# Rebalancing of the projection, operand-splitting and attention stages across ScalarE, VectorE and TensorE, with new semaphores and PSUM placement

A Trainium2 kernel in raw Bass, reviewed for correctness before it was run.

## The reference

~~~python
import numpy as np
import jax
import jax.numpy as jnp
def _softmax(x, axis=-1):
    return jax.nn.softmax(x, axis=axis)
def _gelu(x):
    return jax.nn.gelu(x, approximate=True)
def _silu(x):
    return jax.nn.silu(x)
def _sigmoid(x):
    return jax.nn.sigmoid(x)
def _layernorm(x, axis=-1, eps=1e-05):
    m = jnp.mean(x, axis=axis, keepdims=True)
    v = jnp.var(x, axis=axis, keepdims=True)
    return (x - m) / jnp.sqrt(v + eps)
def _scatter_add(tgt, idx, src, axis=0):
    return tgt.at[idx].add(src)
def _segment_sum(src, seg, n):
    return jax.ops.segment_sum(src, seg, n)
kernel_name = 'mk_conv_seq_d1_conv_nhwc256_r4_55cb96'
def setup_inputs(seed: int=0):
    np.random.seed(seed)
    _w = jnp.asarray
    def _rec_inputs():
        import jax
        import jax.numpy as jnp
        _gk = jax.random.key(seed)
        x = 7.22e-05 + 1 * jax.random.normal(jax.random.fold_in(_gk, 1), (8, 16, 16, 64), jnp.float32)
        return x
    x = _rec_inputs()
    def _L0_conv_setup():
        import jax, jax.numpy as jnp
        import numpy as np
        def _l2n(v, eps=1e-12):
            return v / (jnp.linalg.norm(v) + eps)
        def _sn(W, u):
            v = _l2n(W.T @ u)
            u_new = _l2n(W @ v)
            v = jax.lax.stop_gradient(v)
            u_new = jax.lax.stop_gradient(u_new)
            sigma = u_new @ (W @ v)
            return W / sigma
        def _conv1x1(x, W, b, u):
            return jnp.einsum('bhwc,cd->bhwd', x, _sn(W, u)) + b
        key = jax.random.key(seed)
        ks = jax.random.split(key, 14)
        B, H, W, C = (8, 16, 16, 64)
        Cq = C // 8
        s = lambda fan_in: 1.0 / np.sqrt(fan_in)
        return {'x': jax.random.normal(ks[0], (B, H, W, C), jnp.float32), 'Wf': jax.random.normal(ks[1], (C, Cq), jnp.float32) * s(C), 'bf': jnp.zeros((Cq,), jnp.float32), 'uf': jax.random.normal(ks[2], (C,), jnp.float32), 'Wg': jax.random.normal(ks[3], (C, Cq), jnp.float32) * s(C), 'bg': jnp.zeros((Cq,), jnp.float32), 'ug': jax.random.normal(ks[4], (C,), jnp.float32), 'Wh': jax.random.normal(ks[5], (C, C), jnp.float32) * s(C), 'bh': jnp.zeros((C,), jnp.float32), 'uh': jax.random.normal(ks[6], (C,), jnp.float32), 'Wc': jax.random.normal(ks[7], (C, C), jnp.float32) * s(C), 'bc': jnp.zeros((C,), jnp.float32), 'uc': jax.random.normal(ks[8], (C,), jnp.float32), 'gamma': jnp.float32(0.7)}
    _L0_conv_all = _L0_conv_setup()
    _L0_conv_in = {k: v for k, v in _L0_conv_all.items() if k in ('Wf', 'bf', 'uf', 'Wg', 'bg', 'ug', 'Wh', 'bh', 'uh', 'Wc', 'bc', 'uc', 'gamma')}
    del _L0_conv_all
    return {'x': x, 'L0_conv_Wf': _L0_conv_in['Wf'], 'L0_conv_bf': _L0_conv_in['bf'], 'L0_conv_uf': _L0_conv_in['uf'], 'L0_conv_Wg': _L0_conv_in['Wg'], 'L0_conv_bg': _L0_conv_in['bg'], 'L0_conv_ug': _L0_conv_in['ug'], 'L0_conv_Wh': _L0_conv_in['Wh'], 'L0_conv_bh': _L0_conv_in['bh'], 'L0_conv_uh': _L0_conv_in['uh'], 'L0_conv_Wc': _L0_conv_in['Wc'], 'L0_conv_bc': _L0_conv_in['bc'], 'L0_conv_uc': _L0_conv_in['uc'], 'L0_conv_gamma': _L0_conv_in['gamma']}
def reference(x, L0_conv_Wf, L0_conv_bf, L0_conv_uf, L0_conv_Wg, L0_conv_bg, L0_conv_ug, L0_conv_Wh, L0_conv_bh, L0_conv_uh, L0_conv_Wc, L0_conv_bc, L0_conv_uc, L0_conv_gamma):
    import jax
    import jax.numpy as jnp
    def _L0_conv_ref(x, Wf, bf, uf, Wg, bg, ug, Wh, bh, uh, Wc, bc, uc, gamma):
        import jax, jax.numpy as jnp
        import numpy as np
        def _l2n(v, eps=1e-12):
            return v / (jnp.linalg.norm(v) + eps)
        def _sn(W, u):
            v = _l2n(W.T @ u)
            u_new = _l2n(W @ v)
            v = jax.lax.stop_gradient(v)
            u_new = jax.lax.stop_gradient(u_new)
            sigma = u_new @ (W @ v)
            return W / sigma
        def _conv1x1(x, W, b, u):
            return jnp.einsum('bhwc,cd->bhwd', x, _sn(W, u)) + b
        B, H, W, C = x.shape
        N = H * W
        flat = lambda t: t.reshape(B, N, t.shape[-1])
        f = flat(_conv1x1(x, Wf, bf, uf))
        g = flat(_conv1x1(x, Wg, bg, ug))
        h = flat(_conv1x1(x, Wh, bh, uh))
        s = jnp.einsum('bqd,bkd->bqk', g, f)
        beta = jax.nn.softmax(s, axis=-1)
        o = jnp.einsum('bqk,bkc->bqc', beta, h)
        o = o.reshape(B, H, W, C)
        o = _conv1x1(o, Wc, bc, uc)
        return gamma * o + x
    def _gn(v, G=32, eps=1e-05):
        B_, H_, W_, C_ = v.shape
        g = v.reshape(B_, H_, W_, G, C_ // G)
        m = jnp.mean(g, axis=(1, 2, 4), keepdims=True)
        s = jnp.var(g, axis=(1, 2, 4), keepdims=True)
        return ((g - m) / jnp.sqrt(s + eps)).reshape(v.shape)
    def _ln_c(v, eps=1e-06):
        m = jnp.mean(v, axis=-1, keepdims=True)
        s = jnp.var(v, axis=-1, keepdims=True)
        return (v - m) / jnp.sqrt(s + eps)
    def _ln_t(v, eps=1e-05):
        m = jnp.mean(v, axis=-1, keepdims=True)
        s = jnp.var(v, axis=-1, keepdims=True)
        return (v - m) / jnp.sqrt(s + eps)
    def _to_tokens(v):
        B_, H_, W_, C_ = v.shape
        return v.reshape(B_, H_ * W_, C_)
    def _from_tokens(t, like):
        return t.reshape(like.shape)
    x = _L0_conv_ref(x, L0_conv_Wf, L0_conv_bf, L0_conv_uf, L0_conv_Wg, L0_conv_bg, L0_conv_ug, L0_conv_Wh, L0_conv_bh, L0_conv_uh, L0_conv_Wc, L0_conv_bc, L0_conv_uc, L0_conv_gamma)
    return x
_drawn_inputs = setup_inputs
def setup_inputs(seed=0):
    import zlib
    import numpy as np
    out = dict(_drawn_inputs(seed))
    spreads = {'L0_conv_bf': (0.0, 0.8),
     'L0_conv_bg': (0.0, 0.369),
     'L0_conv_bh': (0.0, 0.1),
     'L0_conv_bc': (0.0, 0.1)}
    factors = {'L0_conv_uh': 3.383, 'L0_conv_uc': 3.322}
    for name, (base, spread) in spreads.items():
        noise = np.random.default_rng([zlib.crc32(name.encode()), seed]).standard_normal(out[name].shape)
        drawn = base * np.exp(spread * noise) if base else spread * noise
        out[name] = jnp.asarray(drawn.astype(out[name].dtype))
    for name, factor in factors.items():
        out[name] = (out[name] * factor).astype(out[name].dtype)
    return out
~~~

## The kernel before

This version passed the check below.

~~~python
from contextlib import ExitStack
import numpy as np
import concourse.bass as bass
from concourse import mybir
P = 128
B, N, C, D = 8, 256, 64, 8
CHUNKS = 2
SETS = B // CHUNKS
PAIRS = SETS // 2
J = N // P
ROWS = P // SETS
BLOCKS = ROWS // D
V1 = C + 1
EPS = 1e-12
F32 = mybir.dt.float32
F32R = mybir.dt.float32r
ALU = mybir.AluOpType
ACT = mybir.ActivationFunctionType
AX_X = mybir.AxisListType.X
COLS = {}
_at = 0
for _name, _n in (("w_fg", D), ("w_hc", C), ("u_fg", 1), ("u_hc", 1), ("norm_rhs", 8), ("half", 2), ("b_h", 1),
                  ("w_g", 2 * ROWS), ("w_f", 2 * ROWS), ("bias_g", 1), ("bias_f", 1), ("neg_level_g", 1),
                  ("neg_level_f", 1), ("gamma", 1), ("w_hT", P), ("b_c", C)):
    COLS[_name] = (_at, _at + _n)
    _at += _n
NCONST = _at
NORM_CONST = COLS["w_g"][0]
def attention(nc, xt, x, consts, out):
    x_tok = x.rearrange("(s c) (p j) f -> c p s (j f)", c=CHUNKS, j=J)
    out_tok = out.rearrange("(s c) (p j) f -> c p s (j f)", c=CHUNKS, j=J)
    with ExitStack() as ctx:
        def sb(name, shape, dt=F32):
            return ctx.enter_context(nc.sbuf_tensor(name, shape, dt))
        def bank(name):
            return ctx.enter_context(nc.psum_tensor(name, [P, 512], F32))
        def sem(name):
            return ctx.enter_context(nc.semaphore(name))
        cst = sb("cst", [P, NCONST])
        x_t = sb("x_t", [P, CHUNKS, PAIRS, N])
        x_sb = sb("x_sb", [P, CHUNKS, SETS, J, C])
        y = sb("y", [P, 2])
        junk = sb("junk", [P, D + C])
        twice_norm = sb("twice_norm", [P, 2, 4])
        root = sb("root", [P, 8])
        recip_root = sb("recip_root", [P, 8])
        newton = sb("newton", [P, 8])
        r_y = sb("r_y", [P, 2, 2])
        r_w = sb("r_w", [P, 2, 2])
        r_w1 = sb("r_w1", [P, 2, 2])
        inv_sigma = sb("inv_sigma", [P, 2, 2])
        v_scale = sb("v_scale", [P, 1])
        bias_row = sb("bias_row", [P, C])
        bias_out = sb("bias_out", [P, C])
        w_v = sb("w_v", [P, 2, C])
        gf = sb("gf", [P, CHUNKS, 2, N])
        gf_hi = sb("gf_hi", [P, CHUNKS, 2, N], F32R)
        g_op = sb("g_op", [P, CHUNKS, N], F32R)
        f_lv = sb("f_lv", [P, CHUNKS, N], F32R)
        f_op = sb("f_op", [P, SETS, CHUNKS, N], F32R)
        ident = sb("ident", [P, P])
        neg_ones = sb("neg_ones", [P, P], F32R)
        v_sb = sb("v_sb", [P, CHUNKS, PAIRS, J, 2, V1])
        row_max = sb("row_max", [P, B, J])
        max_diag = sb("max_diag", [P, 2, J, P], F32R)
        p_t = sb("p_t", [P, 2, J, N])
        r_sum = sb("r_sum", [P, B, J])
        o_sb = sb("o_sb", [P, B, J, C])
        warm = sb("warm", [P, 2], mybir.dt.bfloat16)
        table_out = sb("table_out", [P, 1])
        ps_norm = bank("ps_norm")
        ps_gf = [bank("ps_gf0"), bank("ps_gf1")]
        ps_s = [bank("ps_s0"), bank("ps_s1")]
        ps_st = [bank("ps_st0"), bank("ps_st1")]
        ps_v = bank("ps_v")
        def const(name, lo=0, hi=P):
            a, b = COLS[name]
            return cst[lo:hi, a:b]
        norm_consts_in = sem("norm_consts_in")
        consts_in = sem("consts_in")
        xt_in = [sem("xt_in0"), sem("xt_in1")]
        x_in = [sem("x_in0"), sem("x_in1")]
        warm_set = sem("warm_set")
        zeros_set = sem("zeros_set")
        ident_zero = sem("ident_zero")
        ident_set = sem("ident_set")
        ones_set = sem("ones_set")
        t_ready = sem("t_ready")
        y_ready = sem("y_ready")
        norm_rhs_ready = sem("norm_rhs_ready")
        norms_ready = sem("norms_ready")
        roots_ready = sem("roots_ready")
        sigma_step = sem("sigma_step")
        sigma_ready = sem("sigma_ready")
        v_scale_ready = sem("v_scale_ready")
        bias_step = sem("bias_step")
        bias_ready = sem("bias_ready")
        x_bias_ready = sem("x_bias_ready")
        wv_ready = sem("wv_ready")
        wv_copied = sem("wv_copied")
        gf_ready = sem("gf_ready")
        gf_copied = sem("gf_copied")
        hi_ready = sem("hi_ready")
        g_ready = sem("g_ready")
        f_level_ready = sem("f_level_ready")
        f_ready = sem("f_ready")
        v_ready = sem("v_ready")
        v_copied = sem("v_copied")
        scores_ready = sem("scores_ready")
        max_ready = sem("max_ready")
        diag_ready = sem("diag_ready")
        scores_t_ready = sem("scores_t_ready")
        probs_ready = sem("probs_ready")
        out_ready = sem("out_ready")
        recip_ready = sem("recip_ready")
        scaled = sem("scaled")
        summed = sem("summed")
        last_done = sem("last_done")
        stored = sem("stored")
        block = ctx.enter_context(nc.Block())
        def values(ps):
            return ps[:, :].rearrange("p (a j e f) -> p a j e f", a=PAIRS, j=J, e=2)
        norm_rhs = const("norm_rhs").rearrange("p (n a) -> p n a", n=2)
        squares = ps_norm[:, 256:264]
        def outputs(k):
            return ps_gf[k % 2][:, 0:2 * J * V1].rearrange("p (b j f) -> p b j f", b=2, j=J)
        def output(i, j):
            if i == B - 1:
                return [ps_norm, ps_v][j][:, 0:V1]
            return outputs(i // 2)[:, i % 2, j]
        @block.sync
        def _(sp):
            sp.dma_start(cst[:, 0:NORM_CONST], consts[:, 0:NORM_CONST]).then_inc(norm_consts_in, 16)
            sp.dma_start(cst[:, NORM_CONST:], consts[:, NORM_CONST:]).then_inc(consts_in, 16)
            sp.dma_start(x_t[:, 1], xt[:, 1]).then_inc(xt_in[1], 16)
            for c in range(CHUNKS):
                sp.dma_start(x_sb[:, c].rearrange("p s j f -> p s (j f)"), x_tok[c]).then_inc(x_in[c], 16)
            for k in range(B // 2 - 1):
                c, s = divmod(2 * k, SETS)
                sp.wait_ge(summed, k + 1)
                sp.dma_start(out_tok[c][:, s:s + 2],
                             o_sb[:, 2 * k:2 * k + 2].rearrange("p b j f -> p b (j f)")).then_inc(stored, 16)
            for i in (B - 2, B - 1):
                sp.wait_ge(last_done, J * (i - (B - 2)) + J)
                sp.dma_start(out_tok[i // SETS][:, i % SETS],
                             o_sb[:, i].rearrange("p j f -> p (j f)")).then_inc(stored, 16)
            sp.wait_ge(stored, 16 * (B // 2 + 1))
        @block.gpsimd
        def _(pool):
            pool.memset(ident[:, :], 0.0).then_inc(ident_zero, 1)
            pool.wait_ge(ident_zero, 1)
            pool.affine_select(out=ident[:, :], in_=ident[:, :], compare_op=ALU.not_equal, fill=1.0, base=0,
                               pattern=[[-1, P]], channel_multiplier=1).then_inc(ident_set, 1)
            pool.memset(v_sb[:, :, :, :, :, C:V1], 1.0).then_inc(ones_set, 1)
            pool.wait_ge(bias_ready, 1)
            for c in range(CHUNKS):
                pool.wait_ge(x_in[c], 16)
                xs = x_sb[:, c].rearrange("p s j f -> p (s j) f")
                pool.tensor_tensor(xs, xs, bias_out[:, :].unsqueeze(1).to_broadcast([P, SETS * J, C]),
                                   ALU.add).then_inc(x_bias_ready, 1)
            for k in range(B // 2 - 1):
                c, s = divmod(2 * k, SETS)
                pool.wait_ge(scaled, k + 1)
                pool.wait_ge(x_bias_ready, c + 1)
                pool.tensor_tensor(o_sb[:, 2 * k:2 * k + 2], o_sb[:, 2 * k:2 * k + 2], x_sb[:, c, s:s + 2],
                                   ALU.add).then_inc(summed, 1)
        @block.scalar
        def _(act):
            act.dma_start(x_t[:, 0], xt[:, 0]).then_inc(xt_in[0], 16)
            act.wait_ge(warm_set, 1)
            act.activation(table_out[:, :], warm[:, 0:1], ACT.Sqrt)
            act.wait_ge(wv_ready, 1)
            act.wait_ge(zeros_set, 1)
            for e in range(2):
                act.activation(w_v[C * e:C * e + C, e, :], ps_v[C * e:C * e + C, 0:C], ACT.Copy).then_inc(wv_copied, 1)
            act.wait_ge(norms_ready, 1)
            act.activation(root[:, :], squares, ACT.Sqrt).then_inc(roots_ready, 1)
            act.wait_ge(sigma_ready, 1)
            act.wait_ge(consts_in, 16)
            def project(c):
                act.wait_ge(gf_ready, c + 1)
                for n, (name, w) in enumerate((("bias_g", 1), ("bias_f", 0))):
                    act.activation(gf[:, c, n], ps_gf[c][:, N * n:N * n + N], ACT.Identity, bias=const(name),
                                   scale=inv_sigma[:, 0, w:w + 1]).then_inc(gf_copied, 1)
            def copy_values(c):
                act.wait_ge(v_ready, c + 1)
                act.wait_ge(v_scale_ready, 1)
                act.activation(v_sb[:, c, :, :, :, 0:C], values([ps_v, ps_norm][c]), ACT.Copy,
                               scale=v_scale[:, 0:1]).then_inc(v_copied, 1)
            project(0)
            project(1)
            for i in range(B):
                act.wait_ge(scores_t_ready, i + 1)
                if i >= 2:
                    act.wait_ge(out_ready, J * (i - 1))
                act.activation(p_t[:, i % 2].rearrange("p j n -> p (j n)"), ps_st[i % 2][:, :],
                               ACT.Exp).then_inc(probs_ready, 1)
                if i in (0, 1):
                    copy_values(i)
        @block.vector
        def _(dve):
            dve.memset(warm[:, :], 0.0).then_inc(warm_set, 1)
            dve.memset(w_v[:, :, :], 0.0).then_inc(zeros_set, 1)
            dve.memset(neg_ones[:, :].bitcast(F32), -1.0).then_inc(zeros_set, 1)
            dve.memset(f_op[:, :, :, :].bitcast(F32), 0.0).then_inc(zeros_set, 1)
            dve.wait_ge(t_ready, 1)
            dve.wait_ge(norm_consts_in, 16)
            for n, (name, lo, w) in enumerate((("w_fg", 0, D), ("w_hc", D, C))):
                dve.tensor_tensor_reduce(junk[:, lo:lo + w], ps_norm[:, lo:lo + w], const(name), 1.0, 0.0, ALU.mult,
                                         ALU.add, y[:, n:n + 1]).then_inc(y_ready, 1)
            dve.wait_ge(y_ready, 2)
            dve.tensor_tensor(norm_rhs[:, :, 0:2], const("half").unsqueeze(1).to_broadcast([P, 2, 2]),
                              y[:, :].unsqueeze(2).to_broadcast([P, 2, 2]), ALU.mult).then_inc(norm_rhs_ready, 1)
            dve.wait_ge(roots_ready, 1)
            dve.reciprocal(recip_root[:, :], root[:, :]).then_inc(sigma_step, 1)
            dve.wait_ge(sigma_step, 1)
            dve.tensor_tensor(newton[:, :], squares, recip_root[:, :], ALU.mult).then_inc(sigma_step, 1)
            dve.wait_ge(sigma_step, 2)
            dve.tensor_tensor(twice_norm[:, :, :].rearrange("p n a -> p (n a)"), newton[:, :], root[:, :],
                              ALU.add).then_inc(sigma_step, 1)
            dve.wait_ge(sigma_step, 3)
            dve.reciprocal(r_y[:, :, :], twice_norm[:, :, 0:2]).then_inc(sigma_step, 1)
            dve.wait_ge(sigma_step, 4)
            dve.scalar_tensor_tensor(out=r_w[:, :, :], in0=twice_norm[:, :, 2:4], scalar=2 * EPS, in1=r_y[:, :, :],
                                     op0=ALU.add, op1=ALU.mult).then_inc(sigma_step, 1)
            dve.wait_ge(sigma_step, 5)
            dve.tensor_scalar(r_w1[:, :, :], r_w[:, :, :], EPS, 1.0, ALU.mult, ALU.add).then_inc(sigma_step, 1)
            dve.wait_ge(sigma_step, 6)
            dve.tensor_tensor(inv_sigma[:, :, :], r_w1[:, :, :], r_w[:, :, :], ALU.mult).then_inc(sigma_ready, 1)
            dve.wait_ge(sigma_ready, 1)
            dve.tensor_scalar(v_scale[:, :], inv_sigma[:, 1, 0:1], inv_sigma[:, 1, 1:2], const("gamma"), ALU.mult,
                              ALU.mult).then_inc(v_scale_ready, 1)
            dve.scalar_tensor_tensor(out=bias_row[:, :], in0=ps_norm[:, 128:128 + C], scalar=inv_sigma[:, 1, 1:2],
                                     in1=const("b_c"), op0=ALU.mult, op1=ALU.add).then_inc(bias_step, 1)
            dve.wait_ge(bias_step, 1)
            dve.tensor_scalar(bias_out[:, :], bias_row[:, :], const("gamma"), None, ALU.mult).then_inc(bias_ready, 1)
            def split(c):
                dve.wait_ge(gf_copied, 2 * c + 2)
                dve.tensor_copy(gf_hi[:, c], gf[:, c]).then_inc(hi_ready, 1)
                dve.wait_ge(hi_ready, c + 1)
                dve.scalar_tensor_tensor(out=f_lv[:, c], in0=gf_hi[:, c, 1].bitcast(F32), scalar=const("neg_level_f"),
                                         in1=gf[:, c, 1], op0=ALU.mult, op1=ALU.add).then_inc(f_level_ready, 1)
                dve.scalar_tensor_tensor(out=g_op[:, c], in0=gf_hi[:, c, 0].bitcast(F32), scalar=const("neg_level_g"),
                                         in1=gf[:, c, 0], op0=ALU.mult, op1=ALU.add).then_inc(g_ready, 1)
                dve.wait_ge(f_level_ready, c + 1)
                for s in range(SETS):
                    rows = slice(ROWS * s, ROWS * s + ROWS)
                    dve.tensor_copy(f_op[rows, s, c], f_lv[rows, c]).then_inc(f_ready, 1)
            def maxima(i):
                dve.wait_ge(scores_ready, i + 1)
                dve.tensor_reduce(row_max[:, i], ps_s[i % 2][:, :].rearrange("p (j n) -> p j n", j=J), AX_X,
                                  ALU.max).then_inc(max_ready, 1)
            def diagonal(i):
                dve.wait_ge(max_ready, i + 1)
                if i >= 2:
                    dve.wait_ge(scores_t_ready, i - 1)
                dve.tensor_tensor(max_diag[:, i % 2], ident[:, :].unsqueeze(1).to_broadcast([P, J, P]),
                                  row_max[:, i].unsqueeze(2).to_broadcast([P, J, P]), ALU.mult).then_inc(diag_ready, 1)
            def finish(k):
                dve.wait_ge(out_ready, J * (2 * k + 2))
                dve.reciprocal(r_sum[:, 2 * k:2 * k + 2], outputs(k)[:, :, :, C]).then_inc(recip_ready, 1)
                dve.wait_ge(recip_ready, k + 1)
                dve.tensor_tensor(o_sb[:, 2 * k:2 * k + 2], outputs(k)[:, :, :, 0:C],
                                  r_sum[:, 2 * k:2 * k + 2].unsqueeze(3).to_broadcast([P, 2, J, C]),
                                  ALU.mult).then_inc(scaled, 1)
            split(0)
            dve.wait_ge(ident_set, 1)
            maxima(0)
            for i in range(B):
                if i + 1 < B:
                    maxima(i + 1)
                diagonal(i)
                if i == 0:
                    split(1)
                if i % 2 == 1 and i >= 3:
                    finish(i // 2 - 1)
            dve.wait_ge(x_bias_ready, CHUNKS)
            for i in (B - 2, B - 1):
                for j in range(J):
                    dve.wait_ge(out_ready, J * i + (J if i < B - 1 else j + 1))
                    dve.reciprocal(r_sum[:, i, j:j + 1], output(i, j)[:, C:V1]).then_inc(recip_ready, 1)
                    dve.wait_ge(recip_ready, B // 2 - 1 + J * (i - (B - 2)) + j + 1)
                    dve.scalar_tensor_tensor(out=o_sb[:, i, j], in0=output(i, j)[:, 0:C],
                                             scalar=r_sum[:, i, j:j + 1], in1=x_sb[:, i // SETS, i % SETS, j],
                                             op0=ALU.mult, op1=ALU.add).then_inc(last_done, 1)
        @block.tensor
        def _(pe):
            mm = nc.tensor.matmul
            pe.wait_ge(warm_set, 1)
            for _ in range(WARM):
                mm(ps_s[0][:, 0:256], warm[:, 0:1].to_broadcast([P, P]), warm[:, 0:1].to_broadcast([P, 256]),
                   start=True, stop=True)
            pe.wait_ge(norm_consts_in, 16)
            for lo in (0, C):
                rows = (lo, lo + C)
                for u, w, col, n in (("u_fg", "w_fg", 0, D), ("u_hc", "w_hc", D, C)):
                    mm(ps_norm[lo:lo + C, col:col + n], const(u, *rows).to_broadcast([C, C]), const(w, *rows),
                       start=True, stop=True)
            mm(ps_norm[:, 128:128 + C], const("b_h", C, P).to_broadcast([C, P]), const("w_hc", C, P),
               start=True, stop=True).then_inc(t_ready, 1)
            def project(c):
                pe.wait_ge(xt_in[c], 16)
                for n, w in enumerate(("w_g", "w_f")):
                    for a in range(PAIRS):
                        last = mm(ps_gf[c][2 * ROWS * a:2 * ROWS * (a + 1), N * n:N * n + N], const(w), x_t[:, c, a],
                                  start=True, stop=True)
                last.then_inc(gf_ready, 1)
            def values_of(c):
                if c == 0:
                    pe.wait_ge(wv_copied, 2)
                else:
                    pe.wait_ge(bias_step, 1)
                ps = values([ps_v, ps_norm][c])
                for a in range(PAIRS):
                    for j in range(J):
                        last = mm(ps[:, a, j].rearrange("p e f -> p (e f)"), x_t[:, c, a, P * j:P * j + P],
                                  w_v[:, :, :].rearrange("p e f -> p (e f)"), start=True, stop=True)
                last.then_inc(v_ready, 1)
            def scores(i):
                c, s = divmod(i, SETS)
                pe.wait_ge(g_ready, c + 1)
                pe.wait_ge(f_ready, i + 1)
                if i >= 2:
                    pe.wait_ge(max_ready, i - 1)
                for j in range(J):
                    last = mm(ps_s[i % 2][:, N * j:N * j + N], g_op[:, c, P * j:P * j + P], f_op[:, s, c],
                              start=True, stop=True)
                last.then_inc(scores_ready, 1)
            def scores_t(i):
                c, s = divmod(i, SETS)
                if i >= 2:
                    pe.wait_ge(probs_ready, i - 1)
                ps = ps_st[i % 2][:, :].rearrange("p (k n) -> p k n", k=J)
                for k in range(J):
                    mm(ps[:, k], f_op[:, s, c, P * k:P * k + P], g_op[:, c], start=(k == 0), stop=False,
                       skip_group_check=True)
                pe.wait_ge(diag_ready, i + 1)
                for j in range(J):
                    last = mm(ps[:, :, P * j:P * j + P], neg_ones[:, :],
                              max_diag[:, i % 2, j].unsqueeze(1).to_broadcast([P, J, P]), start=False,
                              stop=(j == J - 1), skip_group_check=True)
                last.then_inc(scores_t_ready, 1)
            def attend(i):
                c, s = divmod(i, SETS)
                a, e = divmod(s, 2)
                pe.wait_ge(probs_ready, i + 1)
                pe.wait_ge(v_copied, c + 1)
                if i % 2 == 0:
                    if i >= 4:
                        pe.wait_ge(scaled, i // 2 - 1)
                    else:
                        pe.wait_ge(gf_copied, i + 2)
                if i == 0:
                    pe.wait_ge(ones_set, 1)
                for j in range(J):
                    for k in range(J):
                        last = mm(output(i, j), p_t[:, i % 2, k, P * j:P * j + P],
                                  v_sb[:, c, a, k, e], start=(k == 0), stop=(k == J - 1))
                    last.then_inc(out_ready, 1)
            pe.wait_ge(consts_in, 16)
            mm(ps_v[:, 0:C], const("w_hT", C, P), const("w_hc", C, P), start=True, stop=True).then_inc(wv_ready, 1)
            project(0)
            pe.wait_ge(norm_rhs_ready, 1)
            for n in range(2):
                last = mm(squares[:, 4 * n:4 * n + 4], y[:, n:n + 1].to_broadcast([P, P]), norm_rhs[:, n],
                          start=True, stop=True)
            last.then_inc(norms_ready, 1)
            project(1)
            values_of(0)
            pe.wait_ge(zeros_set, 3)
            scores(0)
            scores(1)
            values_of(1)
            for i in range(B):
                scores_t(i)
                if i + 2 < B:
                    scores(i + 2)
                if i >= 1:
                    attend(i - 1)
            attend(B - 1)
WARM = 15
def pack_constants(Wf, bf, uf, Wg, bg, ug, Wh, bh, uh, Wc, bc, uc, gamma):
    z = np.zeros((P, NCONST), np.float32)
    def col(name):
        return z[:, COLS[name][0]:COLS[name][1]]
    col("w_fg")[:C], col("w_fg")[C:] = Wf, Wg
    col("w_hc")[:C], col("w_hc")[C:] = Wh, Wc
    col("u_fg")[:, 0] = np.concatenate([uf, ug])
    col("u_hc")[:, 0] = np.concatenate([uh, uc])
    for n, u in enumerate((uf, ug, uh, uc)):
        col("norm_rhs")[C * (n % 2):C * (n % 2) + C, 4 * (n // 2) + 2 + n % 2] = u
    col("half")[:C, 0] = 1.0
    col("half")[C:, 1] = 1.0
    col("bias_g")[:, 0] = np.tile(bg, P // D)
    col("bias_f")[:, 0] = np.tile(bf, P // D)
    part = np.arange(P) // D % BLOCKS
    col("neg_level_g")[:, 0] = np.where(part // 2 == 1, -1.0, 0.0)
    col("neg_level_f")[:, 0] = np.where(part % 2 == 1, -1.0, 0.0)
    col("gamma")[:] = gamma
    col("b_h")[C:, 0] = bh
    for e in range(2):
        rows, cols = slice(C * e, C * e + C), slice(ROWS * e, ROWS * e + ROWS)
        col("w_g")[rows, cols] = np.tile(Wg, (1, BLOCKS))
        col("w_f")[rows, cols] = np.tile(Wf, (1, BLOCKS))
        col("w_hT")[C:, C * e:C * e + C] = Wh.T
    col("b_c")[:] = bc
    return z
def kernel(**inputs):
    import numpy as _np
    import concourse.bacc as _bacc
    from concourse.bass_utils import run_bass_kernel_spmd as _run
    a = {k.replace("L0_conv_", ""): _np.asarray(v) for k, v in inputs.items()}
    x = a.pop("x")
    shape = x.shape
    xt = x.reshape(PAIRS, 2, CHUNKS, P, J, C).transpose(1, 5, 2, 0, 4, 3).reshape(P, CHUNKS, PAIRS, N)
    arrays = {"in_xt": _np.ascontiguousarray(xt), "in_x": _np.ascontiguousarray(x.reshape(B, N, C)),
              "in_consts": pack_constants(**a)}
    nc = _bacc.Bacc("TRN2", target_bir_lowering=False, num_devices=1)
    args = [nc.dram_tensor(k, v.shape, F32, kind="ExternalInput").ap() for k, v in arrays.items()]
    out = nc.dram_tensor("out", (B, N, C), F32, kind="ExternalOutput").ap()
    attention(nc, *args, out)
    r = _run(nc, [arrays], core_ids=[0])
    return r.results[0]["out"].reshape(shape)
~~~

## The change

The change shortens the path from the spectral norms to the first scores and overlaps more of the attention loop. VectorE scales the first chunk's f projection out of a spare score bank while ScalarE handles g, and the two engines share the placement of f into its zero-padded operand. The Exp table is loaded early, the warm-up operand becomes a built-in constant, and the bias product moves to `ps_s[1]` so that the values of chunk 1 can be computed sooner. A third `p_t` slot lets `attend` run two images behind the transposed scores.

~~~diff
--- before.py
+++ after.py
@@ -62,13 +62,13 @@
         neg_ones = sb("neg_ones", [P, P], F32R)
         v_sb = sb("v_sb", [P, CHUNKS, PAIRS, J, 2, V1])
         row_max = sb("row_max", [P, B, J])
         max_diag = sb("max_diag", [P, 2, J, P], F32R)
-        p_t = sb("p_t", [P, 2, J, N])
+        p_t = sb("p_t", [P, 3, J, N])
         r_sum = sb("r_sum", [P, B, J])
         o_sb = sb("o_sb", [P, B, J, C])
-        warm = sb("warm", [P, 2], mybir.dt.bfloat16)
-        table_out = sb("table_out", [P, 1])
+        one = nc.const_aps.tensor(1.0, [P, 1], mybir.dt.bfloat16)
+        table_out = sb("table_out", [P, 2])
         ps_norm = bank("ps_norm")
         ps_gf = [bank("ps_gf0"), bank("ps_gf1")]
         ps_s = [bank("ps_s0"), bank("ps_s1")]
         ps_st = [bank("ps_st0"), bank("ps_st1")]
@@ -79,9 +79,8 @@
         norm_consts_in = sem("norm_consts_in")
         consts_in = sem("consts_in")
         xt_in = [sem("xt_in0"), sem("xt_in1")]
         x_in = [sem("x_in0"), sem("x_in1")]
-        warm_set = sem("warm_set")
         zeros_set = sem("zeros_set")
         ident_zero = sem("ident_zero")
         ident_set = sem("ident_set")
         ones_set = sem("ones_set")
@@ -96,15 +95,18 @@
         bias_step = sem("bias_step")
         bias_ready = sem("bias_ready")
         x_bias_ready = sem("x_bias_ready")
         wv_ready = sem("wv_ready")
+        bh_wc_ready = sem("bh_wc_ready")
         wv_copied = sem("wv_copied")
         gf_ready = sem("gf_ready")
-        gf_copied = sem("gf_copied")
-        hi_ready = sem("hi_ready")
+        g_copied = sem("g_copied")
+        f_copied = sem("f_copied")
+        g_hi_ready = sem("g_hi_ready")
+        f_hi_ready = sem("f_hi_ready")
         g_ready = sem("g_ready")
         f_level_ready = sem("f_level_ready")
-        f_ready = sem("f_ready")
+        f_ready = [sem(f"f_ready{s}") for s in range(SETS)]
         v_ready = sem("v_ready")
         v_copied = sem("v_copied")
         scores_ready = sem("scores_ready")
         max_ready = sem("max_ready")
@@ -121,8 +123,9 @@
         def values(ps):
             return ps[:, :].rearrange("p (a j e f) -> p a j e f", a=PAIRS, j=J, e=2)
         norm_rhs = const("norm_rhs").rearrange("p (n a) -> p n a", n=2)
         squares = ps_norm[:, 256:264]
+        bh_wc = ps_s[1][:, 0:C]
         def outputs(k):
             return ps_gf[k % 2][:, 0:2 * J * V1].rearrange("p (b j f) -> p b j f", b=2, j=J)
         def output(i, j):
             if i == B - 1:
@@ -166,41 +169,49 @@
                                    ALU.add).then_inc(summed, 1)
         @block.scalar
         def _(act):
             act.dma_start(x_t[:, 0], xt[:, 0]).then_inc(xt_in[0], 16)
-            act.wait_ge(warm_set, 1)
-            act.activation(table_out[:, :], warm[:, 0:1], ACT.Sqrt)
+            act.activation(table_out[:, 0:1], one, ACT.Sqrt)
+            act.wait_ge(norms_ready, 1)
+            act.activation(root[:, :], squares, ACT.Sqrt).then_inc(roots_ready, 1)
+            act.activation(table_out[:, 1:2], one, ACT.Exp)
             act.wait_ge(wv_ready, 1)
             act.wait_ge(zeros_set, 1)
             for e in range(2):
                 act.activation(w_v[C * e:C * e + C, e, :], ps_v[C * e:C * e + C, 0:C], ACT.Copy).then_inc(wv_copied, 1)
-            act.wait_ge(norms_ready, 1)
-            act.activation(root[:, :], squares, ACT.Sqrt).then_inc(roots_ready, 1)
             act.wait_ge(sigma_ready, 1)
-            act.wait_ge(consts_in, 16)
-            def project(c):
+            def project(c, name, n, w):
                 act.wait_ge(gf_ready, c + 1)
-                for n, (name, w) in enumerate((("bias_g", 1), ("bias_f", 0))):
-                    act.activation(gf[:, c, n], ps_gf[c][:, N * n:N * n + N], ACT.Identity, bias=const(name),
-                                   scale=inv_sigma[:, 0, w:w + 1]).then_inc(gf_copied, 1)
+                act.activation(gf[:, c, n], ps_gf[c][:, N * n:N * n + N], ACT.Identity, bias=const(name),
+                               scale=inv_sigma[:, 0, w:w + 1]).then_inc([g_copied, f_copied][n], 1)
+            def place_f(c, s):
+                rows = slice(ROWS * s, ROWS * s + ROWS)
+                act.wait_ge(f_level_ready, c + 1)
+                act.wait_ge(zeros_set, 3)
+                act.activation(f_op[rows, s, c], f_lv[rows, c], ACT.Copy).then_inc(f_ready[s], 1)
             def copy_values(c):
                 act.wait_ge(v_ready, c + 1)
                 act.wait_ge(v_scale_ready, 1)
                 act.activation(v_sb[:, c, :, :, :, 0:C], values([ps_v, ps_norm][c]), ACT.Copy,
                                scale=v_scale[:, 0:1]).then_inc(v_copied, 1)
-            project(0)
-            project(1)
+            project(0, "bias_g", 0, 1)
+            act.wait_ge(g_copied, 1)
+            act.activation(gf_hi[:, 0, 0], gf[:, 0, 0], ACT.Copy).then_inc(g_hi_ready, 1)
+            project(1, "bias_f", 1, 0)
+            place_f(0, 1)
+            place_f(0, 2)
+            project(1, "bias_g", 0, 1)
+            place_f(0, 3)
             for i in range(B):
                 act.wait_ge(scores_t_ready, i + 1)
-                if i >= 2:
-                    act.wait_ge(out_ready, J * (i - 1))
-                act.activation(p_t[:, i % 2].rearrange("p j n -> p (j n)"), ps_st[i % 2][:, :],
+                if i >= 3:
+                    act.wait_ge(out_ready, J * (i - 2))
+                act.activation(p_t[:, i % 3].rearrange("p j n -> p (j n)"), ps_st[i % 2][:, :],
                                ACT.Exp).then_inc(probs_ready, 1)
-                if i in (0, 1):
+                if i < CHUNKS:
                     copy_values(i)
         @block.vector
         def _(dve):
-            dve.memset(warm[:, :], 0.0).then_inc(warm_set, 1)
             dve.memset(w_v[:, :, :], 0.0).then_inc(zeros_set, 1)
             dve.memset(neg_ones[:, :].bitcast(F32), -1.0).then_inc(zeros_set, 1)
             dve.memset(f_op[:, :, :, :].bitcast(F32), 0.0).then_inc(zeros_set, 1)
             dve.wait_ge(t_ready, 1)
@@ -227,26 +238,30 @@
             dve.tensor_scalar(r_w1[:, :, :], r_w[:, :, :], EPS, 1.0, ALU.mult, ALU.add).then_inc(sigma_step, 1)
             dve.wait_ge(sigma_step, 6)
             dve.tensor_tensor(inv_sigma[:, :, :], r_w1[:, :, :], r_w[:, :, :], ALU.mult).then_inc(sigma_ready, 1)
             dve.wait_ge(sigma_ready, 1)
-            dve.tensor_scalar(v_scale[:, :], inv_sigma[:, 1, 0:1], inv_sigma[:, 1, 1:2], const("gamma"), ALU.mult,
-                              ALU.mult).then_inc(v_scale_ready, 1)
-            dve.scalar_tensor_tensor(out=bias_row[:, :], in0=ps_norm[:, 128:128 + C], scalar=inv_sigma[:, 1, 1:2],
-                                     in1=const("b_c"), op0=ALU.mult, op1=ALU.add).then_inc(bias_step, 1)
-            dve.wait_ge(bias_step, 1)
-            dve.tensor_scalar(bias_out[:, :], bias_row[:, :], const("gamma"), None, ALU.mult).then_inc(bias_ready, 1)
-            def split(c):
-                dve.wait_ge(gf_copied, 2 * c + 2)
-                dve.tensor_copy(gf_hi[:, c], gf[:, c]).then_inc(hi_ready, 1)
-                dve.wait_ge(hi_ready, c + 1)
+            def output_bias():
+                dve.wait_ge(bh_wc_ready, 1)
+                dve.tensor_scalar(v_scale[:, :], inv_sigma[:, 1, 0:1], inv_sigma[:, 1, 1:2], const("gamma"), ALU.mult,
+                                  ALU.mult).then_inc(v_scale_ready, 1)
+                dve.scalar_tensor_tensor(out=bias_row[:, :], in0=bh_wc, scalar=inv_sigma[:, 1, 1:2],
+                                         in1=const("b_c"), op0=ALU.mult, op1=ALU.add).then_inc(bias_step, 1)
+                dve.wait_ge(bias_step, 1)
+                dve.tensor_scalar(bias_out[:, :], bias_row[:, :], const("gamma"), None, ALU.mult).then_inc(bias_ready, 1)
+            def split_f(c):
+                dve.wait_ge(f_copied, c + 1)
+                dve.tensor_copy(gf_hi[:, c, 1], gf[:, c, 1]).then_inc(f_hi_ready, 1)
+                dve.wait_ge(f_hi_ready, c + 1)
                 dve.scalar_tensor_tensor(out=f_lv[:, c], in0=gf_hi[:, c, 1].bitcast(F32), scalar=const("neg_level_f"),
                                          in1=gf[:, c, 1], op0=ALU.mult, op1=ALU.add).then_inc(f_level_ready, 1)
+            def split_g(c):
+                dve.wait_ge(g_hi_ready, c + 1)
                 dve.scalar_tensor_tensor(out=g_op[:, c], in0=gf_hi[:, c, 0].bitcast(F32), scalar=const("neg_level_g"),
                                          in1=gf[:, c, 0], op0=ALU.mult, op1=ALU.add).then_inc(g_ready, 1)
+            def place_f(c, s):
+                rows = slice(ROWS * s, ROWS * s + ROWS)
                 dve.wait_ge(f_level_ready, c + 1)
-                for s in range(SETS):
-                    rows = slice(ROWS * s, ROWS * s + ROWS)
-                    dve.tensor_copy(f_op[rows, s, c], f_lv[rows, c]).then_inc(f_ready, 1)
+                dve.tensor_copy(f_op[rows, s, c], f_lv[rows, c]).then_inc(f_ready[s], 1)
             def maxima(i):
                 dve.wait_ge(scores_ready, i + 1)
                 dve.tensor_reduce(row_max[:, i], ps_s[i % 2][:, :].rearrange("p (j n) -> p j n", j=J), AX_X,
                                   ALU.max).then_inc(max_ready, 1)
@@ -262,17 +277,30 @@
                 dve.wait_ge(recip_ready, k + 1)
                 dve.tensor_tensor(o_sb[:, 2 * k:2 * k + 2], outputs(k)[:, :, :, 0:C],
                                   r_sum[:, 2 * k:2 * k + 2].unsqueeze(3).to_broadcast([P, 2, J, C]),
                                   ALU.mult).then_inc(scaled, 1)
-            split(0)
+            dve.wait_ge(gf_ready, 1)
+            dve.wait_ge(consts_in, 16)
+            dve.tensor_scalar(gf[:, 0, 1], ps_st[0][:, 0:N], inv_sigma[:, 0, 0:1], const("bias_f"), ALU.mult,
+                              ALU.add).then_inc(f_copied, 1)
+            split_f(0)
+            split_g(0)
+            place_f(0, 0)
+            output_bias()
             dve.wait_ge(ident_set, 1)
             maxima(0)
             for i in range(B):
                 if i + 1 < B:
                     maxima(i + 1)
                 diagonal(i)
                 if i == 0:
-                    split(1)
+                    split_f(1)
+                    for s in range(SETS):
+                        place_f(1, s)
+                if i == 1:
+                    dve.wait_ge(g_copied, 2)
+                    dve.tensor_copy(gf_hi[:, 1, 0], gf[:, 1, 0]).then_inc(g_hi_ready, 1)
+                    split_g(1)
                 if i % 2 == 1 and i >= 3:
                     finish(i // 2 - 1)
             dve.wait_ge(x_bias_ready, CHUNKS)
             for i in (B - 2, B - 1):
@@ -285,32 +313,31 @@
                                              op0=ALU.mult, op1=ALU.add).then_inc(last_done, 1)
         @block.tensor
         def _(pe):
             mm = nc.tensor.matmul
-            pe.wait_ge(warm_set, 1)
             for _ in range(WARM):
-                mm(ps_s[0][:, 0:256], warm[:, 0:1].to_broadcast([P, P]), warm[:, 0:1].to_broadcast([P, 256]),
+                mm(ps_s[0][:, 0:256], one.to_broadcast([P, P]), one.to_broadcast([P, 256]),
                    start=True, stop=True)
             pe.wait_ge(norm_consts_in, 16)
             for lo in (0, C):
                 rows = (lo, lo + C)
                 for u, w, col, n in (("u_fg", "w_fg", 0, D), ("u_hc", "w_hc", D, C)):
-                    mm(ps_norm[lo:lo + C, col:col + n], const(u, *rows).to_broadcast([C, C]), const(w, *rows),
-                       start=True, stop=True)
-            mm(ps_norm[:, 128:128 + C], const("b_h", C, P).to_broadcast([C, P]), const("w_hc", C, P),
-               start=True, stop=True).then_inc(t_ready, 1)
+                    last = mm(ps_norm[lo:lo + C, col:col + n], const(u, *rows).to_broadcast([C, C]), const(w, *rows),
+                              start=True, stop=True)
+            last.then_inc(t_ready, 1)
             def project(c):
                 pe.wait_ge(xt_in[c], 16)
                 for n, w in enumerate(("w_g", "w_f")):
                     for a in range(PAIRS):
-                        last = mm(ps_gf[c][2 * ROWS * a:2 * ROWS * (a + 1), N * n:N * n + N], const(w), x_t[:, c, a],
+                        ps = ps_st[0][:, 0:N] if (c, n) == (0, 1) else ps_gf[c][:, N * n:N * n + N]
+                        last = mm(ps[2 * ROWS * a:2 * ROWS * (a + 1)], const(w), x_t[:, c, a],
                                   start=True, stop=True)
                 last.then_inc(gf_ready, 1)
             def values_of(c):
                 if c == 0:
                     pe.wait_ge(wv_copied, 2)
                 else:
-                    pe.wait_ge(bias_step, 1)
+                    pe.wait_ge(sigma_step, 2)
                 ps = values([ps_v, ps_norm][c])
                 for a in range(PAIRS):
                     for j in range(J):
                         last = mm(ps[:, a, j].rearrange("p e f -> p (e f)"), x_t[:, c, a, P * j:P * j + P],
@@ -318,26 +345,29 @@
                 last.then_inc(v_ready, 1)
             def scores(i):
                 c, s = divmod(i, SETS)
                 pe.wait_ge(g_ready, c + 1)
-                pe.wait_ge(f_ready, i + 1)
+                pe.wait_ge(f_ready[s], c + 1)
                 if i >= 2:
                     pe.wait_ge(max_ready, i - 1)
                 for j in range(J):
                     last = mm(ps_s[i % 2][:, N * j:N * j + N], g_op[:, c, P * j:P * j + P], f_op[:, s, c],
                               start=True, stop=True)
                 last.then_inc(scores_ready, 1)
+            def scores_t_bank(i):
+                return ps_st[i % 2][:, :].rearrange("p (k n) -> p k n", k=J)
             def scores_t(i):
                 c, s = divmod(i, SETS)
                 if i >= 2:
                     pe.wait_ge(probs_ready, i - 1)
-                ps = ps_st[i % 2][:, :].rearrange("p (k n) -> p k n", k=J)
+                ps = scores_t_bank(i)
                 for k in range(J):
                     mm(ps[:, k], f_op[:, s, c, P * k:P * k + P], g_op[:, c], start=(k == 0), stop=False,
                        skip_group_check=True)
+            def subtract_maxima(i):
                 pe.wait_ge(diag_ready, i + 1)
                 for j in range(J):
-                    last = mm(ps[:, :, P * j:P * j + P], neg_ones[:, :],
+                    last = mm(scores_t_bank(i)[:, :, P * j:P * j + P], neg_ones[:, :],
                               max_diag[:, i % 2, j].unsqueeze(1).to_broadcast([P, J, P]), start=False,
                               stop=(j == J - 1), skip_group_check=True)
                 last.then_inc(scores_t_ready, 1)
             def attend(i):
@@ -348,36 +378,42 @@
                 if i % 2 == 0:
                     if i >= 4:
                         pe.wait_ge(scaled, i // 2 - 1)
                     else:
-                        pe.wait_ge(gf_copied, i + 2)
+                        pe.wait_ge(g_copied, i // 2 + 1)
+                        pe.wait_ge(f_copied, i // 2 + 1)
                 if i == 0:
                     pe.wait_ge(ones_set, 1)
                 for j in range(J):
                     for k in range(J):
-                        last = mm(output(i, j), p_t[:, i % 2, k, P * j:P * j + P],
+                        last = mm(output(i, j), p_t[:, i % 3, k, P * j:P * j + P],
                                   v_sb[:, c, a, k, e], start=(k == 0), stop=(k == J - 1))
                     last.then_inc(out_ready, 1)
-            pe.wait_ge(consts_in, 16)
-            mm(ps_v[:, 0:C], const("w_hT", C, P), const("w_hc", C, P), start=True, stop=True).then_inc(wv_ready, 1)
-            project(0)
             pe.wait_ge(norm_rhs_ready, 1)
             for n in range(2):
                 last = mm(squares[:, 4 * n:4 * n + 4], y[:, n:n + 1].to_broadcast([P, P]), norm_rhs[:, n],
                           start=True, stop=True)
             last.then_inc(norms_ready, 1)
+            pe.wait_ge(consts_in, 16)
+            project(0)
+            mm(ps_v[:, 0:C], const("w_hT", C, P), const("w_hc", C, P), start=True, stop=True).then_inc(wv_ready, 1)
+            mm(bh_wc, const("b_h", C, P).to_broadcast([C, P]), const("w_hc", C, P), start=True,
+               stop=True).then_inc(bh_wc_ready, 1)
             project(1)
             values_of(0)
+            values_of(1)
             pe.wait_ge(zeros_set, 3)
             scores(0)
+            pe.wait_ge(bias_step, 1)
             scores(1)
-            values_of(1)
             for i in range(B):
                 scores_t(i)
                 if i + 2 < B:
                     scores(i + 2)
-                if i >= 1:
-                    attend(i - 1)
+                if i >= 2:
+                    attend(i - 2)
+                subtract_maxima(i)
+            attend(B - 2)
             attend(B - 1)
 WARM = 15
 def pack_constants(Wf, bf, uf, Wg, bg, ug, Wh, bh, uh, Wc, bc, uc, gamma):
     z = np.zeros((P, NCONST), np.float32)
~~~

## The check

The check is the build for the chip, then a run in the instruction-level simulator with its race detector on. The run must end, and the outputs must be finite and agree with the reference within bounds. The ways it can end:

A. it passes
B. a data race: two accesses to the same memory (SBUF, PSUM or DRAM) that nothing orders, a PSUM bank conflict among them
C. a semaphore race: a wait that different increments can meet, or an increment or clear that is not ordered with a wait and can change what the wait sees
D. deadlock or hang: instructions wait on each other for ever, whether the build finds the cycle, the simulator stops, or the run times out
E. NaN or inf turns up in an output or on the way
F. wrong values: finite, but they differ from the reference by more than the check allows
G. a read of memory that was never written or still holds another tile's data, or an access out of bounds
H. the build refuses the kernel: no space, an operand or instruction that the hardware rules do not allow, or a check of the builder such as low-precision accumulation
I. the chip stops the program with an error

## The review, before the run

**Semaphores with two producers (highest risk).** Before the change, each counting semaphore that compute instructions incremented had one engine behind it. Three kinds now have two.

`g_hi_ready`: ScalarE gives count 1 and VectorE gives count 2. VectorE issues its own increment only after `split_g(0)` has waited for count 1. The order is fixed, so this is safe.

`f_copied`: VectorE increments it for chunk 0 with `dve.tensor_scalar(gf[:, 0, 1], ps_st[0][:, 0:N], ...)`. ScalarE increments it for chunk 1 in `project(1, "bias_f", 1, 0)`.
- ScalarE reaches that point after `sigma_ready`, `gf_ready >= 2` and its own `g_copied`. None of these depends on VectorE's `tensor_scalar`, which itself needs only `sigma_ready`, `gf_ready >= 1` and `consts_in`. The two increments are unordered.
- `split_f(0)` then waits `dve.wait_ge(f_copied, c + 1)`, that is, for 1. Either increment meets it.
- If ScalarE's arrives first, `tensor_copy(gf_hi[:, 0, 1], gf[:, 0, 1])` is released while the producer on the same engine may still be writing. The Trainium skill's VectorE page says that the pipeline drain does not make a same-engine read after write safe, so this wait carries weight.
- Likely timing favours VectorE: one 256-column operation against three ScalarE operations. That is timing, not order.

`f_ready[s]`: chunk 1 always comes from VectorE; chunk 0 comes from ScalarE for s = 1, 2, 3.
- s = 1 is ordered: VectorE passes `maxima(1)` first, which needs `scores(1)`, which waited for `f_ready[1] >= 1`.
- s = 2 and s = 3 are not. VectorE's `place_f(1, 2)` and `place_f(1, 3)` follow `scores_ready >= 2` and `f_copied >= 2`. ScalarE reaches both of those before it issues `place_f(0, 2)`. So `pe.wait_ge(f_ready[s], c + 1)` in `scores(2)` and `scores(3)` can formally be met by chunk 1's increment.

**PSUM reuse.**
- `ps_st[0]` holds chunk 0's f. `scores_t(0)` overwrites it after `f_ready[0]`, which follows the read through VectorE's chain.
- `bh_wc` in `ps_s[1]`: `bh_wc_ready` orders the read, and `pe.wait_ge(bias_step, 1)` holds `scores(1)`. Safe.
- `ps_norm`: `values_of(1)` waits `sigma_step >= 2`, the `newton` read. ScalarE's read of `squares` is earlier through `roots_ready`. Safe.
- `ps_gf`: `attend(0)` waits for g's copy, and `attend(2)` waits for both copies at 2. `attend(4)` and `attend(6)` wait `scaled` 1 and 2. Safe.
- Between `scores_t(i)` and `subtract_maxima(i)` only other banks are written, so the accumulation bits survive.

**`p_t` with three slots.** `exp(i)` waits `out_ready >= J * (i - 2)`, exactly the end of `attend(i - 3)`. Safe for i = 3 to 7.

**Deadlock.** Walking all eight trips:
- `attend(i - 2)` and `scores_t(i)` need `probs_ready` i - 1.
- `subtract_maxima(i)` needs `diagonal(i)`, which needs `maxima(i + 1)`, from `scores(i + 1)` one trip earlier.
- `finish(k)` needs `attend(2k + 1)`, issued before `subtract_maxima(2k + 3)`.

No cycle.

**Constants.** ScalarE lost its `consts_in` wait, but `gf_ready` and `wv_ready` follow TensorE's wait on it. VectorE now waits directly. `one` replaces a memset tile; this relies on a built-in bf16 1.0 and is a small build risk.

**Layout and numerics.** ScalarE's `place_f` uses 32 partitions from 32, 64 and 96, after `zeros_set >= 3`. The fp32r copy on ScalarE should round as VectorE's does. `tensor_scalar` multiplies by `inv_sigma[:, 0, 0:1]` and adds `bias_f`, matching the replaced activation.

The place that deserves least trust is `f_copied` at the first `split_f`, then `f_ready[2]` and `f_ready[3]`. Values would probably come out right in one simulated timing, but a detector that asks which increments can meet a wait should object.

A 0.24, B 0.07, C 0.60, D 0.02, E 0.01, F 0.02, G 0.01, H 0.02, I 0.01

Forecast: C

## The result

The version failed with a semaphore race.

~~~text
SemaphoreRace: Activation (I-107) increments semaphore 126:f_copied from 1 to 2 and is not ordered after DVE (I-176)'s wait for it >= 1, which can be met by DVE (I-174) (incremented it to 1) and also by this update: on hardware the wait may pass after either.
~~~

## The repair

A later version passed the same check. Against the failing version:

~~~diff
--- before.py
+++ after.py
@@ -99,13 +99,13 @@
         bh_wc_ready = sem("bh_wc_ready")
         wv_copied = sem("wv_copied")
         gf_ready = sem("gf_ready")
-        g_copied = sem("g_copied")
-        f_copied = sem("f_copied")
-        g_hi_ready = sem("g_hi_ready")
+        g_copied = [sem(f"g_copied{c}") for c in range(CHUNKS)]
+        f_copied = [sem(f"f_copied{c}") for c in range(CHUNKS)]
+        g_hi_ready = [sem(f"g_hi_ready{c}") for c in range(CHUNKS)]
         f_hi_ready = sem("f_hi_ready")
         g_ready = sem("g_ready")
         f_level_ready = sem("f_level_ready")
-        f_ready = [sem(f"f_ready{s}") for s in range(SETS)]
+        f_ready = [[sem(f"f_ready{c}{s}") for s in range(SETS)] for c in range(CHUNKS)]
         v_ready = sem("v_ready")
         v_copied = sem("v_copied")
         scores_ready = sem("scores_ready")
@@ -182,20 +182,20 @@
             def project(c, name, n, w):
                 act.wait_ge(gf_ready, c + 1)
                 act.activation(gf[:, c, n], ps_gf[c][:, N * n:N * n + N], ACT.Identity, bias=const(name),
-                               scale=inv_sigma[:, 0, w:w + 1]).then_inc([g_copied, f_copied][n], 1)
+                               scale=inv_sigma[:, 0, w:w + 1]).then_inc([g_copied, f_copied][n][c], 1)
             def place_f(c, s):
                 rows = slice(ROWS * s, ROWS * s + ROWS)
                 act.wait_ge(f_level_ready, c + 1)
                 act.wait_ge(zeros_set, 3)
-                act.activation(f_op[rows, s, c], f_lv[rows, c], ACT.Copy).then_inc(f_ready[s], 1)
+                act.activation(f_op[rows, s, c], f_lv[rows, c], ACT.Copy).then_inc(f_ready[c][s], 1)
             def copy_values(c):
                 act.wait_ge(v_ready, c + 1)
                 act.wait_ge(v_scale_ready, 1)
                 act.activation(v_sb[:, c, :, :, :, 0:C], values([ps_v, ps_norm][c]), ACT.Copy,
                                scale=v_scale[:, 0:1]).then_inc(v_copied, 1)
             project(0, "bias_g", 0, 1)
-            act.wait_ge(g_copied, 1)
-            act.activation(gf_hi[:, 0, 0], gf[:, 0, 0], ACT.Copy).then_inc(g_hi_ready, 1)
+            act.wait_ge(g_copied[0], 1)
+            act.activation(gf_hi[:, 0, 0], gf[:, 0, 0], ACT.Copy).then_inc(g_hi_ready[0], 1)
             project(1, "bias_f", 1, 0)
             place_f(0, 1)
             place_f(0, 2)
@@ -248,19 +248,19 @@
                 dve.wait_ge(bias_step, 1)
                 dve.tensor_scalar(bias_out[:, :], bias_row[:, :], const("gamma"), None, ALU.mult).then_inc(bias_ready, 1)
             def split_f(c):
-                dve.wait_ge(f_copied, c + 1)
+                dve.wait_ge(f_copied[c], 1)
                 dve.tensor_copy(gf_hi[:, c, 1], gf[:, c, 1]).then_inc(f_hi_ready, 1)
                 dve.wait_ge(f_hi_ready, c + 1)
                 dve.scalar_tensor_tensor(out=f_lv[:, c], in0=gf_hi[:, c, 1].bitcast(F32), scalar=const("neg_level_f"),
                                          in1=gf[:, c, 1], op0=ALU.mult, op1=ALU.add).then_inc(f_level_ready, 1)
             def split_g(c):
-                dve.wait_ge(g_hi_ready, c + 1)
+                dve.wait_ge(g_hi_ready[c], 1)
                 dve.scalar_tensor_tensor(out=g_op[:, c], in0=gf_hi[:, c, 0].bitcast(F32), scalar=const("neg_level_g"),
                                          in1=gf[:, c, 0], op0=ALU.mult, op1=ALU.add).then_inc(g_ready, 1)
             def place_f(c, s):
                 rows = slice(ROWS * s, ROWS * s + ROWS)
                 dve.wait_ge(f_level_ready, c + 1)
-                dve.tensor_copy(f_op[rows, s, c], f_lv[rows, c]).then_inc(f_ready[s], 1)
+                dve.tensor_copy(f_op[rows, s, c], f_lv[rows, c]).then_inc(f_ready[c][s], 1)
             def maxima(i):
                 dve.wait_ge(scores_ready, i + 1)
                 dve.tensor_reduce(row_max[:, i], ps_s[i % 2][:, :].rearrange("p (j n) -> p j n", j=J), AX_X,
@@ -281,7 +281,7 @@
             dve.wait_ge(gf_ready, 1)
             dve.wait_ge(consts_in, 16)
             dve.tensor_scalar(gf[:, 0, 1], ps_st[0][:, 0:N], inv_sigma[:, 0, 0:1], const("bias_f"), ALU.mult,
-                              ALU.add).then_inc(f_copied, 1)
+                              ALU.add).then_inc(f_copied[0], 1)
             split_f(0)
             split_g(0)
             place_f(0, 0)
@@ -297,8 +297,8 @@
                     for s in range(SETS):
                         place_f(1, s)
                 if i == 1:
-                    dve.wait_ge(g_copied, 2)
-                    dve.tensor_copy(gf_hi[:, 1, 0], gf[:, 1, 0]).then_inc(g_hi_ready, 1)
+                    dve.wait_ge(g_copied[1], 1)
+                    dve.tensor_copy(gf_hi[:, 1, 0], gf[:, 1, 0]).then_inc(g_hi_ready[1], 1)
                     split_g(1)
                 if i % 2 == 1 and i >= 3:
                     finish(i // 2 - 1)
@@ -346,7 +346,7 @@
             def scores(i):
                 c, s = divmod(i, SETS)
                 pe.wait_ge(g_ready, c + 1)
-                pe.wait_ge(f_ready[s], c + 1)
+                pe.wait_ge(f_ready[c][s], 1)
                 if i >= 2:
                     pe.wait_ge(max_ready, i - 1)
                 for j in range(J):
@@ -379,8 +379,8 @@
                     if i >= 4:
                         pe.wait_ge(scaled, i // 2 - 1)
                     else:
-                        pe.wait_ge(g_copied, i // 2 + 1)
-                        pe.wait_ge(f_copied, i // 2 + 1)
+                        pe.wait_ge(g_copied[i // 2], 1)
+                        pe.wait_ge(f_copied[i // 2], 1)
                 if i == 0:
                     pe.wait_ge(ones_set, 1)
                 for j in range(J):
~~~

## Why

**The fault.** `f_copied` is one counter with two engines behind it, and nothing orders the two. The failing version has two increments of it:

- VectorE, chunk 0: `dve.tensor_scalar(gf[:, 0, 1], ps_st[0][:, 0:N], ...)` with `.then_inc(f_copied, 1)`.
- ScalarE, chunk 1: `project(1, "bias_f", 1, 0)`, which ends in `.then_inc([g_copied, f_copied][n], 1)` with n = 1.

Each engine has only one such increment, so I-174 is the first and I-107 the second. The only wait on VectorE for a count of 1 is `dve.wait_ge(f_copied, c + 1)` in `split_f(0)`. That is the wait attributed to I-176.

**Order of events.** After `sigma_ready`, VectorE's increment needs `gf_ready` at 1 and `consts_in`. ScalarE's needs `gf_ready` at 2 and ScalarE's own two earlier operations, the chunk 0 g projection and its `gf_hi` copy. TensorE raises `gf_ready` to 2 in `project(1)`, which waits only for `xt_in[1]` and TensorE's earlier work. Nothing on ScalarE's path follows `split_f(0)`.

The run saw VectorE first (0 to 1) and ScalarE second (1 to 2). The reverse order is equally permitted. Count 1 would then mean that chunk 1's f is in place, while `tensor_copy(gf_hi[:, c, 1], gf[:, c, 1])` reads chunk 0's.

The earlier version had the same counting style in `gf_copied`, but ScalarE alone incremented it, in program order, so a count identified its producer. Moving one projection to VectorE removed that property.

**The repair.** `f_copied = [sem(f"f_copied{c}") for c in range(CHUNKS)]`, with `.then_inc(f_copied[0], 1)`, the indexed increment in `project`, and `dve.wait_ge(f_copied[c], 1)`, removes the reported race. Each semaphore now has exactly one increment, so only the right producer can meet the wait. This is a cure: the wait now carries the dependency it was written for. The `f_copied[i // 2]` wait in `attend` follows from the renaming.

**The second group.** `f_ready` becomes one semaphore per chunk and set. By the code this closes another race of the same kind. In the failing version ScalarE gives chunk 0's increment for sets 1 to 3, and VectorE gives chunk 1's.

- For set 1, VectorE's `place_f(1, 1)` follows `maxima(1)`, hence `scores(1)`, which has already waited.
- For sets 2 and 3, VectorE's increments are ordered neither after ScalarE's `place_f(0, 2)` and `place_f(0, 3)` nor after the waits in `scores(2)` and `scores(3)`.

The tool names only `f_copied`. Whether it would have reported `f_ready` next with `f_copied` alone repaired is not run.

**Lines that order did not require.** `g_copied` is incremented by ScalarE alone. `g_hi_ready` has two engines, but VectorE's increment comes in program order after `split_g(0)` has waited for 1. Splitting these two is uniform naming as far as the code shows. The `p_t` slots, the bias product in `ps_s[1]`, the constant `one` and the delayed `attend` are unchanged by the repair and have no part in this.

**Not settled.** The repair was run only as a whole, so which of its four groups the checker needed is shown for `f_copied` alone. The failing run does not show whether its values were right.

## On a chip

It could do harm: if ScalarE's increment landed first, the `tensor_copy` could read `gf[:, 0, 1]` before the preceding VectorE write had landed, and the Trainium skill's page "VectorE: DVE Perf Modes" says that program order on that engine does not protect such a read. The result would be wrong values without an error, but ScalarE would have to finish three operations before VectorE finished one, so it may be rare. The possibility rests on the code and that page; no run on a chip is shown.

## The review in hindsight

The forecast was right, and the deciding step was to list every semaphore with two producers and ask of each whether the later increment is ordered after the earlier wait. That separated `g_hi_ready`, which is ordered, from `f_copied`, and named the very wait, both increments and both engines that the message reports. It also kept "That is timing, not order" apart, which fits a run in which VectorE did come first.

One sentence on `f_ready` is loose: "ScalarE reaches both of those before it issues `place_f(0, 2)`". `scores_ready` is raised by TensorE; what ScalarE supplies beforehand includes `place_f(0, 1)` and the chunk 1 f projection, on which those counts depend. The conclusion for sets 2 and 3 still follows from the code, though no run isolates it.

## What to carry to other kernels

When a change moves one step of a counted sequence to another engine, list the increments of its semaphore by engine again. A wait for count n identifies its producers only if every increment beyond those n is ordered after them, as in `gf_copied` with its one engine, or after that wait, as in `g_hi_ready`; `f_copied` had neither. Where it is not, give each producing event its own semaphore and wait for that event's full increment, which is 1 for the compute instructions here and 16 for a DMA. A run in which the increments arrive in the intended order does not establish that order.
